# A change to a kernel

A Trainium2 kernel in raw Bass for eight cores. Each change is traced through the code before it is run; then its result is given, and at the end why.

## The inputs

From the reference program:

~~~python
kernel_name = 'mk_prb_d1_jaxref_1024_ba21f0'
def setup_inputs(seed: int = 0):
    np.random.seed(seed)
    _w = jnp.asarray
    def _L0_attn_setup():
        import jax, jax.numpy as jnp
        import numpy as np
        D_MODEL = 1024
        N_HEADS = 16
        HEAD_DIM = D_MODEL // N_HEADS
        ROPE_BASE = 10000.0
        def _rope_tables(T, dtype=jnp.float32):
            half = HEAD_DIM // 2
            inv_freq = 1.0 / ROPE_BASE ** (jnp.arange(0, HEAD_DIM, 2, dtype=jnp.float32) / HEAD_DIM)
            t = jnp.arange(T, dtype=jnp.float32)
            freqs = jnp.einsum('i,j->ij', t, inv_freq)
            return (jnp.cos(freqs).astype(dtype), jnp.sin(freqs).astype(dtype))
        def _apply_rotary(x, cos, sin):
            B, T, H, D = x.shape
            xr = x.reshape(B, T, H, D // 2, 2)
            x0, x1 = (xr[..., 0], xr[..., 1])
            c = cos[None, :, None, :]
            s = sin[None, :, None, :]
            out = jnp.stack([x0 * c - x1 * s, x0 * s + x1 * c], axis=-1)
            return out.reshape(B, T, H, D)
        key = jax.random.key(seed)
        ks = jax.random.split(key, 5)
        x = jax.random.normal(ks[0], (4, 1024, D_MODEL), dtype=jnp.float32)
        init = 1.0 / np.sqrt(D_MODEL)
        Wq = jax.random.uniform(ks[1], (D_MODEL, D_MODEL), jnp.float32, -init, init)
        Wk = jax.random.uniform(ks[2], (D_MODEL, D_MODEL), jnp.float32, -init, init)
        Wv = jax.random.uniform(ks[3], (D_MODEL, D_MODEL), jnp.float32, -init, init)
        Wo = jax.random.uniform(ks[4], (D_MODEL, D_MODEL), jnp.float32, -init, init)
        return {'x': x, 'Wq': Wq, 'Wk': Wk, 'Wv': Wv, 'Wo': Wo}
    _L0_attn_in = _L0_attn_setup()
    def _L0_ffn_setup():
        import jax, jax.numpy as jnp
        import numpy as np
        EMB_DIM = 1024
        HIDDEN = int(2 / 3 * 4 * EMB_DIM)
        NUM_EXPERTS = 8
        TOP_K = 2
        B, S = (4, 1024)
        key = jax.random.key(seed)
        ks = jax.random.split(key, 5)
        sc = 1.0 / np.sqrt(EMB_DIM)
        sh = 1.0 / np.sqrt(HIDDEN)
        return {'x': jax.random.normal(ks[0], (B, S, EMB_DIM), dtype=jnp.float32), 'Wg': jax.random.normal(ks[1], (NUM_EXPERTS, EMB_DIM), dtype=jnp.float32) * sc, 'W1': jax.random.normal(ks[2], (NUM_EXPERTS, HIDDEN, EMB_DIM), dtype=jnp.float32) * sc, 'W2': jax.random.normal(ks[3], (NUM_EXPERTS, HIDDEN, EMB_DIM), dtype=jnp.float32) * sc, 'W3': jax.random.normal(ks[4], (NUM_EXPERTS, EMB_DIM, HIDDEN), dtype=jnp.float32) * sh}
    _L0_ffn_in = _L0_ffn_setup()
    _d = {
        "L0_attn_x": _L0_attn_in["x"],
        "L0_attn_Wq": _L0_attn_in["Wq"],
        "L0_attn_Wk": _L0_attn_in["Wk"],
        "L0_attn_Wv": _L0_attn_in["Wv"],
        "L0_attn_Wo": _L0_attn_in["Wo"],
        "L0_ffn_Wg": _L0_ffn_in["Wg"],
        "L0_ffn_W1": _L0_ffn_in["W1"],
        "L0_ffn_W2": _L0_ffn_in["W2"],
        "L0_ffn_W3": _L0_ffn_in["W3"],
    }
    _x0 = _d["L0_attn_x"]
    _d["L0_attn_x"] = jax.random.normal(jax.random.fold_in(jax.random.key(seed), 1), (8, 2048, 1024), dtype=_x0.dtype)
    del _x0
    return _d
~~~

## The kernel

This version passes the check below. Parts that the changes do not touch are left out, as marked.

~~~python
import contextlib
import numpy as np
import concourse.bacc as bacc
import concourse.bass as bass
import concourse.mybir as mybir
from concourse.bass_utils import run_bass_kernel_spmd
F32 = mybir.dt.float32
BF16 = mybir.dt.bfloat16
I32 = mybir.dt.int32
AF = mybir.ActivationFunctionType
ALU = mybir.AluOpType
AX = mybir.AxisListType
T = 2048
D = 1024
KC = 8
NB = 16
NT = 4
NHP = 8
E = 8
HCH = 22
EPS = 1e-5
SCALE = 0.125
NBLK = 39
SLOTS = NBLK * 128
NPAIR = 20
NGRP = 5
HG = ((0, 6), (6, 12), (12, 17), (17, 22))
NQUAD = 10
NH = 8
NPT = 10
LAG = 2
# ... lines 32 to 39 stand in the diff
A_V = 98304
A_AO = 131584
A_W = 164352
A_PT = 180736
A_C1 = 190976
# ... lines 45 to 51 stand in the diff
A_W12 = (0, 112640)
A_W3 = ([145408 + c * 8192 for c in range(6)],
        [0, 8192, 16384, 24576, 112640, 120832])
A_SCR = 202752
A_HQ = (194560, 129024, 200704)
A_CMB = 145408
def n_ch(p):
    return (ORDER[p] + 4) // 4 if p < NB else 0
def groups_until(p, h):
    return sum(NH * n_ch(i) for i in range(p)) + h * n_ch(p)
def group_at(g):
    p = sum(groups_until(i, NH) <= g for i in range(NB))
    g -= groups_until(p, 0)
    return p, g // n_ch(p), g % n_ch(p)
def quad_blocks(q):
    return range(q * 4, min(q * 4 + 4, NBLK))
NPAIRS = HCH * NPAIR
NUNIT = 8 * NBLK
CH_HALF = sum(NH * n_ch(q) + 1 for q in range(NB))
GR_HALF = sum(NH * n_ch(q) for q in range(NB))
def build_nc():
    nc = bacc.Bacc("TRN2", target_bir_lowering=False)
    dt = nc.dram_tensor
    x_in = dt("x", [T, D], F32, kind="ExternalInput").ap()
    wqk_l = dt("wqk_l", [2, 128, 8192], F32, kind="ExternalInput").ap()
    wv_l = dt("wv_l", [128, 8192], F32, kind="ExternalInput").ap()
    wo_r = dt("wo_r", [NHP, 128, 1024], F32, kind="ExternalInput").ap()
    wg_r = dt("wg_r", [128, 64], F32, kind="ExternalInput").ap()
    w12_l = dt("w12_l", [HCH, KC, 128, 2048], F32, kind="ExternalInput").ap()
    w3_l = dt("w3_l", [2, HCH, 128, 4096], F32, kind="ExternalInput").ap()
# ... lines 82 to 86 left out
    out = dt("out", [T, D], F32, kind="ExternalOutput").ap()
    xg = dt("xg", [SLOTS, D], BF16).ap()
    hid_d = dt("hid_d", [HCH, 128, SLOTS], BF16).ap()
    y_d = [dt(f"y_d{h}", [SLOTS, 512], F32).ap() for h in range(2)]
    res_d = dt("res_d", [T, D], F32).ap()
    mr_d = dt("mr_d", [2 * NB, NH, 256], BF16).ap()
    w3_b = dt("w3_b", [2, HCH, 128, 4096], BF16).ap()
    with contextlib.ExitStack() as ctx:
# ... lines 95 to 97 left out
        def at(name, shape, dtype, off):
            return nc.alloc_sbuf_tensor_at(name, shape, dtype, offset=base + off)
        xn = at("xn", [128, KC * T], BF16, A_XN)
        xt = [at(f"xt{b}", [128, D], F32, A_QA + b * 4096) for b in range(NB)]
        xnr = at("xnr", [128, NB * D], BF16, A_AO)
        xnf = [at(f"xnf{i}", [128, D], F32, A_PT + i * 4096) for i in range(2)]
        zt = at("zt", [128, D], BF16, A_PT + 8192)
        rt = [at(f"rt{i}", [128, 136], F32, A_TMP + 6144 + i * 544) for i in range(12)]
        rcs = at("rcs", [128, 560], F32, A_TMP + 6144 + 6528)
        bns = at("bns", [128, NB * 12], F32, A_TMP + 6144 + 8768)
        lnst = at("lnst", [128, 128], F32, A_TMP + 6144 + 9536)
        wgr = at("wgr", [128, 64], F32, A_TMP + 6144 + 10048)
        cst = at("cst", [128, 512], F32, A_TMP)
        snt = at("snt", [128, 1024], F32, A_TMP + 2048)
        t1 = at("t1", [128, 1024], F32, A_TMP + 6144)
        t2 = at("t2", [128, 1024], F32, A_TMP + 10240)
        qkr = [at(f"qkr{i}", [128, 1024], BF16, A_TMP + 14336 + i * 2048) for i in range(2)]
        qa = at("qa", [128, NH * T], BF16, A_QA)
# ... lines 116 to 122 stand in the diff
        tri = at("tri_s", [128, 256], BF16, A_C1)
        i128f = at("i128f", [128, 128], F32, A_C1 + 512)
        cmx = at("cmx", [128, 128], F32, A_C1 + 1024)
        nm = at("nm", [128, 32], F32, A_C1 + 1536)
        rinv = at("rinv", [128, 8], F32, A_C1 + 1664)
        mrow = at("mrow", [8, 256], BF16, A_C1 + 1728)
        i128b = at("i128b", [128, 128], BF16, A_KEEP)
# ... lines 130 to 136 stand in the diff
        w12 = [[at(f"w12_{s}_{k}", [128, 2048], BF16, A_W12[s] + k * 4096) for k in range(KC)]
               for s in range(2)]
        sil = [at(f"sil{i}", [128, 256], F32, A_SCR + i * 1024) for i in range(2)]
        hid = [at(f"hid{i}", [128, 256], BF16, A_SCR + 2048 + i * 512) for i in range(4)]
        hst = [at(f"hst{i}", [128, 1024], BF16, A_SCR + 4096 + i * 2048) for i in range(2)]
        w3 = [[at(f"w3_{s}_{c}", [128, 4096], BF16, A_W3[s][c]) for c in range(6)]
              for s in range(2)]
        hq = [at(f"hq{i}", [128, 6 * 512], BF16, A_HQ[i]) for i in range(3)]
        yac = at("yac", [128, NBLK * 512], F32, A_XG)
        ya = [at(f"ya{i}", [128, 512], F32, 135168 + i * 2048) for i in range(2)]
        yb = [at(f"yb{i}", [128, 512], F32, 139264 + i * 2048) for i in range(2)]
        rb = [at(f"rb{i}", [128, 512], F32, (143360, 206848)[i]) for i in range(2)]
        ya2 = [at(f"yat{i}", [128, 512], F32, A_CMB + i * 2048) for i in range(8)]
        yb2 = [at(f"ybt{i}", [128, 512], F32, A_CMB + 16384 + i * 2048) for i in range(8)]
        rb2 = [at(f"rbt{i}", [128, 512], F32, A_CMB + 32768 + i * 2048) for i in range(8)]
        pp = en(nc.psum_tensor("pp", [128, 4096], F32))
        def sem(n):
            return en(nc.semaphore(n))
        c_i128f, c_tri, c_wgr, c_rc = sem("c_i128f"), sem("c_tri"), sem("c_wgr"), sem("c_rc")
# ... lines 156 to 164 stand in the diff
        d_w3 = (sem("d_w30"), sem("d_w31"))
        d_hq = [sem(f"d_hq{i}") for i in range(3)]
        d_y = sem("d_y")
        d_cv = [sem(f"d_cv{i}") for i in range(8)]
        d_g = (sem("d_g0"), sem("d_g1"))
        d_g2 = [sem(f"d_g2{i}") for i in range(8)]
        d_rb = (sem("d_rb0"), sem("d_rb1"))
        d_rb2 = [sem(f"d_rb2{i}") for i in range(8)]
        d_out = (sem("d_out0"), sem("d_out1"))
        d_out2 = [sem(f"d_out2{i}") for i in range(8)]
        g_zero, g_ones = sem("g_zero"), sem("g_ones")
        v_step = sem("v_step")
        v_var, v_xn, v_xnf = sem("v_var"), sem("v_xn"), sem("v_xnf")
        v_mask, v_dm, v_rt = sem("v_mask"), sem("v_dm"), sem("v_rt")
        a_sd, a_xnr, a_xn, a_e2 = sem("a_sd"), sem("a_xnr"), sem("a_xn"), sem("a_e2")
        p_xt, p_gate, p_rank = sem("p_xt"), sem("p_gate"), sem("p_rank")
        p_qk, p_qt, p_v, p_s1, p_s2, p_pv = (sem("p_qk"), sem("p_qt"), sem("p_v"), sem("p_s1"),
                                             sem("p_s2"), sem("p_pv"))
        v_rps, v_rp, v_mx, v_nm, v_ao = sem("v_rps"), sem("v_rp"), sem("v_mx"), sem("v_nm"), sem("v_ao")
        a_qt, a_v, a_ex, a_aot = sem("a_qt"), sem("a_v"), sem("a_ex"), sem("a_aot")
        p_aot, p_wo, v_wo = sem("p_aot"), sem("p_wo"), sem("v_wo")
        p_h, p_tp, a_sil, a_ev, v_hid = sem("p_h"), sem("p_tp"), sem("a_sil"), sem("a_ev"), sem("v_hid")
        p_y, v_y, v_cmb = sem("p_y"), sem("v_y"), sem("v_cmb")
        block = en(nc.Block())
        xn_kt = xn[:].rearrange("p (k t) -> p k t", k=KC)
        qa_ht = qa[:].rearrange("p (h t) -> p h t", h=NH)
        ka_ht = ka[:].rearrange("p (h t) -> p h t", h=NH)
        va_bh = va[:].rearrange("p (b h c) -> p b h c", b=NB, h=16)
        ao_bh = ao[:].rearrange("p (b h c) -> p b h c", b=NB, h=16)
        xgT_ks = xgT[:].rearrange("p (k t) -> p k t", k=KC)
        yac_jn = yac[:].rearrange("p (j n) -> p j n", j=NBLK)
        gate_ps = pp[:, 3584:3712]
# ... lines 197 to 202 stand in the diff
                    e.dma_start(xt[b][:], x_in[b * 128:(b + 1) * 128, :]).then_inc(d_x[g], 16)
                if g == 0:
                    e.dma_start(wgr[:], wg_r).then_inc(c_wgr, 16)
            e.dma_start(rcs[:], rc_in).then_inc(c_rc, 16)
            e.dma_start(cst[:], ct_in).then_inc(c_ct, 16)
            e.dma_start(snt[:], st_in).then_inc(c_st, 16)
            e.wait_ge(g_zero, 1)
            for j in range(NBLK):
                e.dma_start(xg[j * 128:(j + 1) * 128, :], zt[:]).then_inc(d_zero, 16)
            for half in range(2):
# ... lines 213 to 218 stand in the diff
                    e.wait_ge(d_mw, 16 * (half * NB + p + 1))
                    if half == 1 and p == 0:
                        e.wait_ge(d_qz, 16)
                    qb = ORDER[p]
                    e.dma_start(qa_ht[64:66, :, qb * 128:(qb + 1) * 128],
                                mr_d[half * NB + p].rearrange("h (r t) -> r h t", r=2)).then_inc(d_mr[p % 2], 16)
# ... lines 225 to 241 stand in the diff
                    w = min(1024, SLOTS - gi * 1024)
# ... lines 243 to 248 stand in the diff
                    e.wait_ge(d_cv[0], 16 * HG[0][1])
# ... lines 250 to 272 stand in the diff
                e.wait_ge(d_out2[i], 16 * 2)
        @block.gpsimd
        def _(e):
            e.memset(zt[:], 0.0).then_inc(g_zero, 1)
            e.dma_start(i128b[:], i128_in).then_inc(c_i128b, 16)
            e.dma_start(tri[:], tri_in).then_inc(c_tri, 16)
            for i in range(4):
                e.dma_start(wqk[:, i * 2048:(i + 1) * 2048],
                            wqk_l[0, :, i * 2048:(i + 1) * 2048]).then_inc(d_wqk, 16)
            e.wait_ge(v_xn, NB)
            e.wait_ge(a_xnr, NB)
            e.wait_ge(p_xt, NB)
            e.wait_ge(g_zero, 1)
            e.memset(qa[64:128, :].bitcast(F32), 0.0).then_inc(g_ones, 1)
            e.wait_ge(g_ones, 1)
            e.memset(ka[64:128, :].bitcast(F32), ONES2).then_inc(g_ones, 1)
            e.wait_ge(g_ones, 2)
# ... lines 290 to 304 stand in the diff
                e.dma_start(w3_b[h, c], w3_l[h, c]).then_inc(d_cv[h * 4 + gh], 16)
# ... lines 306 to 336 stand in the diff
                    e.wait_ge(p_h, NPAIR * (c - 1))
                for k in range(KC):
                    e.dma_start(w12[c % 2][k][:], w12_l[c, k]).then_inc(d_w12[c % 2], 16)
            e.wait_ge(d_y, 16 * NQUAD)
            e.wait_ge(a_ev, HCH * NGRP)
            for i in range(2):
                e.wait_ge(d_hst[i], 16 * HCH * NGRP // 2)
            for tb in range(NB):
                if tb >= 2:
                    e.wait_ge(d_out[tb % 2], 16 * (tb // 2))
                e.indirect_dma_start(ya[tb % 2][:], None, y_d[0][:, :], bass.IndirectOffsetOnAxis(
                    ap=slots[:, tb:tb + 1], axis=0)).then_inc(d_g[tb % 2], 16)
                e.indirect_dma_start(yb[tb % 2][:], None, y_d[0][:, :], bass.IndirectOffsetOnAxis(
                    ap=slots[:, NB + tb:NB + tb + 1], axis=0)).then_inc(d_g[tb % 2], 16)
            e.wait_ge(p_y, 7 * NBLK)
            e.wait_ge(d_y, 16 * 2 * NQUAD)
            for tb in range(NB):
                if tb >= 8:
# ... lines 355 to 360 left out
        def _(e):
            e.wait_ge(c_i128f, 16)
            e.wait_ge(c_wgr, 16)
            def gate(b):
                e.wait_ge(v_xnf, b + 1)
                for kc in range(KC):
                    r = e.matmul(pp[:, 3584 + b * 8:3592 + b * 8],
                                 xnf[b % 2][:, kc * 128:(kc + 1) * 128],
                                 wgr[:, kc * 8:(kc + 1) * 8], start=kc == 0, stop=kc == KC - 1)
                r.then_inc(p_gate, 1)
            for b in range(NB):
# ... lines 372 to 375 left out
                for kc in range(KC):
# ... lines 377 to 391 left out
            reg_e = [e.alloc_register(f"blk{i}") for i in range(NBLK)]
            e.wait_ge(a_xn, NB)
# ... lines 394 to 397 left out
            def head_transposes(half, b):
                m = half * NB + b
                e.wait_ge(v_rp, m + 1)
# ... lines 401 to 404 left out
                    r = e.transpose(tp[0:64, (i % 8) * 128:(i % 8 + 1) * 128],
                                    qkr[m % 2][:, i * 64:(i + 1) * 64], i128b[:])
                r.then_inc(p_qt, 1)
            def project_qk(half):
                e.wait_ge(d_wqk, 64 * (half + 1))
                for b in range(NB):
                    m = half * NB + b
                    if b >= 2:
                        e.wait_ge(v_rps, m - 1)
                    for n in range(2):
                        o = (m % 2) * 1024 + n * 512
                        for k in range(KC):
                            r = e.matmul(pp[:, o:o + 512],
                                         xn[:, k * T + b * 128:k * T + (b + 1) * 128],
                                         wqk[:, k * 1024 + n * 512:k * 1024 + (n + 1) * 512],
                                         start=k == 0, stop=k == KC - 1)
                    r.then_inc(p_qk, 1)
                    if b > 0:
# ... lines 423 to 429 stand in the diff
                    e.wait_ge(a_v, b - 1)
                for n in range(2):
                    o = (b % 2) * 1024 + n * 512
# ... lines 433 to 439 stand in the diff
                e.reg_load(reg_e[i], tab[0:1, i:i + 1])
            n1 = 0
            n2 = 0
            npv = 0
            e.wait_ge(g_ones, 3)
            e.wait_ge(a_v, NB)
            def scores(p, h, c):
                nonlocal n1
                q = ORDER[p]
                w = min(512, (q + 1) * 128 - c * 512)
                last = c == n_ch(p) - 1
                o = (n1 % 3) * 512
                if n1 >= 3:
                    e.wait_ge(v_mx, n1 - 2)
                r = e.matmul(pp[:, o:o + w], qa_ht[:, h, q * 128:(q + 1) * 128],
                             ka_ht[:, h, c * 512:c * 512 + w], start=True, stop=not last)
                if last:
# ... lines 457 to 524 left out
            e.wait_ge(d_wo, 16 * NHP)
            e.wait_ge(v_mx, 2 * CH_HALF)
            def rows_out(b):
                e.wait_ge(a_aot, b + 1)
                if b >= 2:
                    e.wait_ge(v_wo, 2 * (b - 1))
                for n in range(2):
                    o = (b % 2) * 1024 + n * 512
                    for hp in range(NHP):
                        r = e.matmul(pp[:, o:o + 512], aot[b % 2][:, hp * 128:(hp + 1) * 128],
                                     wo[hp][:, n * 512:(n + 1) * 512],
                                     start=hp == 0, stop=hp == NHP - 1)
                    r.then_inc(p_wo, 1)
            e.wait_ge(a_ex, 2 * GR_HALF)
            for b in range(NB):
                e.wait_ge(v_ao, 4 * NB)
                if b >= 2:
                    e.wait_ge(a_aot, b - 1)
                tp = pp[:, (4 + b % 2) * 512:(5 + b % 2) * 512].bitcast(BF16)
                for hp in range(NHP):
                    r = e.transpose(tp[:, hp * 128:(hp + 1) * 128],
                                    ao[:, b * D + hp * 128:b * D + (hp + 1) * 128], i128b[:])
                r.then_inc(p_aot, 1)
                if b > 0:
                    rows_out(b - 1)
# ... lines 550 to 556 stand in the diff
                if pi % 4 == 0 and g >= 2:
                    e.wait_ge(a_ev, g - 1)
                e.wait_ge(v_hid, n + 1)
                tp = pp[:, (4 + g % 2) * 512:(5 + g % 2) * 512].bitcast(BF16)
                for j in range(min(2, NBLK - pi * 2)):
                    o = (pi % 4) * 256 + j * 128
                    r = e.transpose(tp[:, o:o + 128], hid[n % 4][:, j * 128:(j + 1) * 128], i128b[:])
                r.then_inc(p_tp, 1)
            for n in range(NPAIRS):
                c, pi = n // NPAIR, n % NPAIR
                if pi == 0:
                    e.wait_ge(d_w12[c % 2], 16 * KC * (c // 2 + 1))
                if n >= 4:
# ... lines 570 to 575 stand in the diff
                    po = (n % 4) * 512 + j * 256
                    for k in range(KC):
                        r = e.matmul(pp[:, po:po + 256],
                                     xgT[:, k * SLOTS + i * 128:k * SLOTS + (i + 1) * 128],
                                     w12[c % 2][k][:, bass.ds(v, 256)],
                                     start=k == 0, stop=k == KC - 1)
                r.then_inc(p_h, 1)
                if n >= 2:
                    transposes(n - 2)
            transposes(NPAIRS - 2)
            transposes(NPAIRS - 1)
            e.wait_ge(a_ev, HCH * NGRP)
            e.wait_ge(v_hid, NPAIRS)
            for h in range(2):
                for gh, (c0, c1) in enumerate(HG):
                    s = h * 4 + gh
                    n_prev = sum(HG[t % 4][1] - HG[t % 4][0] for t in range(s % 2, s + 1, 2))
                    e.wait_ge(d_w3[s % 2], 16 * n_prev)
                    for q in range(NQUAD):
                        n_quad = s * NQUAD + q
                        e.wait_ge(d_hq[n_quad % 3], 16 * (n_quad // 3 + 1))
                        for i in quad_blocks(q):
                            u = s * NBLK + i
# ... lines 599 to 601 left out
                            for c in range(c1 - c0):
                                e.compute_val(v * 2 + (base + A_W3[s % 2][c]))
                            bank = u % 6
                            for c in range(c1 - c0):
                                ho = c * 512 + (i % 4) * 128
                                r = e.matmul(pp[:, bank * 512:(bank + 1) * 512],
                                             hq[n_quad % 3][:, ho:ho + 128],
                                             w3[s % 2][c][:, bass.ds(v, 512)],
                                             start=c == 0, stop=c == c1 - c0 - 1)
                            r.then_inc(p_y, 1)
        @block.scalar
        def _(e):
            def rows(b):
                e.wait_ge(v_xn, b + 1)
                e.copy(xnr[:, b * D:(b + 1) * D], xt[b][:]).then_inc(a_xnr, 1)
            def cols(b):
                e.wait_ge(v_xnf, b + 1)
                e.copy(xn_kt[:, :, b * 128:(b + 1) * 128],
                       xnf[b % 2][:].rearrange("p (k t) -> p k t", k=KC)).then_inc(a_xn, 1)
# ... lines 621 to 634 left out
            def head_evicts(half, b):
                m = half * NB + b
                e.wait_ge(p_qt, m + 1)
# ... lines 638 to 642 left out
            for half in range(2):
                if half == 1:
                    e.wait_ge(p_s2, GR_HALF)
                    e.wait_ge(p_s1, CH_HALF)
                for b in range(NB):
                    head_evicts(half, b)
                if half == 0:
                    for b in range(NB):
                        e.wait_ge(p_v, b + 1)
                        o = (b % 2) * 1024
                        e.copy(va_bh[:, b, :, 0:64],
                               pp[:, o:o + 1024].rearrange("p (h c) -> p h c", h=16)).then_inc(a_v, 1)
                for p in range(NB):
                    for h in range(NH):
                        for c in range(n_ch(p)):
                            w = min(512, (ORDER[p] + 1) * 128 - c * 512)
                            e.wait_ge(p_s2, n2 + 1)
                            if n2 >= NPT:
                                e.wait_ge(p_pv, n2 - NPT + 1)
# ... lines 662 to 673 stand in the diff
                if g >= 2:
                    e.wait_ge(d_hst[g % 2], 16 * (g // 2))
                tp = pp[:, (4 + g % 2) * 512:(5 + g % 2) * 512].bitcast(BF16)
                e.copy(hst[g % 2][:, 0:w], tp[:, 0:w]).then_inc(a_ev, 1)
            e.wait_ge(v_wo, 2 * NB)
            for n in range(NPAIRS):
                w = min(2, NBLK - (n % NPAIR) * 2)
                e.wait_ge(p_h, n + 1)
                if n >= 2:
                    e.wait_ge(v_hid, n - 1)
                hv = pp[:, (n % 4) * 512:(n % 4) * 512 + 512].rearrange("p (j s) -> p j s", j=2)
                e.activation(sil[n % 2][:].rearrange("p (j s) -> p j s", j=2)[:, 0:w, :],
                             hv[:, 0:w, 0:128], AF.Silu).then_inc(a_sil, 1)
                if n % 4 == 1 and n >= 5:
                    evict(n // 4 - 1)
            evict(HCH * NGRP - 1)
            def store_y(h, q):
                blks = quad_blocks(q)
                e.wait_ge(v_y, (h * 4 + 3) * NBLK + blks[-1] + 1)
# ... lines 693 to 729 stand in the diff
            for q in range(NQUAD):
                store_y(1, q)
            for tb in range(NB):
                e.wait_ge(v_cmb, NB + tb + 1)
                e.dma_start(out[tb * 128:(tb + 1) * 128, 512:1024], ya2[tb % 8][:]).then_inc(d_out2[tb % 8], 16)
                if tb < 8:
                    e.dma_start(rb2[tb][:], res_d[(tb + 8) * 128:(tb + 9) * 128, 512:1024]
                                ).then_inc(d_rb2[tb], 16)
        @block.vector
        def _(e):
            n_step = 0
            def step(r):
                nonlocal n_step
                n_step += 1
                r.then_inc(v_step, 1)
                e.wait_ge(v_step, n_step)
            mv = lnst[:, 0:32].rearrange("p (b s) -> p b s", s=2)
            def stats(g):
# ... lines 748 to 765 left out
            def gather_cols(b):
                e.wait_ge(p_xt, b + 1)
                if b >= 2:
                    e.wait_ge(p_gate, b - 1)
                    e.wait_ge(a_xn, b - 1)
# ... lines 771 to 788 left out
            e.wait_ge(p_gate, NB)
# ... lines 790 to 824 left out
            for ex in range(1, E):
                step(e.scalar_tensor_tensor(gt[:, 0:NBLK], rcs[0:1, 256:256 + NBLK], st8[0:1, 16 + ex:17 + ex],
                                            gt[:, 0:NBLK], ALU.is_ge, ALU.add))
            e.tensor_scalar(tab[0:1, 0:NBLK], gt[:, 0:NBLK], 256.0, None, ALU.mult).then_inc(v_rt, 1)
# ... lines 829 to 835 left out
            e.wait_ge(a_xn, NB)
            def rope(half):
                for b in range(NB):
# ... lines 839 to 844 left out
                    e.wait_ge(p_qk, m + 1)
# ... lines 846 to 852 left out
                    if m >= 2:
                        e.wait_ge(p_qt, m - 1)
                    e.tensor_tensor(qkr[m % 2][:], t1[:], t2[:], ALU.add).then_inc(v_rp, 1)
                    e.wait_ge(v_rp, m + 1)
# ... lines 857 to 873 left out
                e.wait_ge(p_s1, n1 + 1)
                if half * NB + p >= 1:
                    e.wait_ge(d_mw, 16 * (half * NB + p))
                step(e.tensor_copy(mrow[0:8, 0:128], pp[0:8, o:o + 128]))
                e.tensor_tensor(mrow[0:8, 128:256], pp[0:8, o:o + 128], mrow[0:8, 0:128],
                                ALU.subtract).then_inc(v_mx, 1)
                n1 += 1
            def attended(half, p, s):
                u = (half * NB + p) * 2 + s
                e.wait_ge(p_pv, half * GR_HALF + groups_until(p, s * 4 + 4))
                o = (6 + u % 2) * 512
                ps = pp[:, o:o + 260].rearrange("p (h c) -> p h c", h=4)
                ri = rinv[:, (u % 2) * 4:(u % 2) * 4 + 4]
                if u >= 2:
                    e.wait_ge(v_ao, u - 1)
                step(e.reciprocal(ri, ps[:, :, 64]))
                e.tensor_tensor(ao_bh[:, ORDER[p], half * 8 + s * 4:half * 8 + s * 4 + 4, :], ps[:, :, 0:64],
                                ri.unsqueeze(2).to_broadcast([128, 4, 64]),
                                ALU.mult).then_inc(v_ao, 1)
            for half in range(2):
                rope(half)
                for i in range(-AHEAD, NB):
                    p = i + AHEAD
                    for h in range(NH):
                        if p < NB:
                            maxima(p, h)
                        if h == 0 and 0 < p <= NB:
                            max_rows(half, p - 1)
                        if h == 2 and i > 0:
                            attended(half, i - 1, 1)
                        if h == 6 and i >= 0:
                            attended(half, i, 0)
                    if p < NB:
# ... lines 907 to 913 stand in the diff
                    k = b * 2 + n
# ... lines 915 to 921 stand in the diff
                e.wait_ge(a_sil, n + 1)
                if n >= 4:
                    e.wait_ge(p_tp, n - 3)
                hv = pp[:, (n % 4) * 512:(n % 4) * 512 + 512].rearrange("p (j s) -> p j s", j=2)
                e.tensor_tensor(hid[n % 4][:].rearrange("p (j s) -> p j s", j=2)[:, 0:w, :],
                                sil[n % 2][:].rearrange("p (j s) -> p j s", j=2)[:, 0:w, :],
                                hv[:, 0:w, 128:256], ALU.mult).then_inc(v_hid, 1)
            def combine(tb):
                p = tb % 2
                e.wait_ge(d_rb[p], 16 * (tb // 2 + 1))
                e.wait_ge(d_g[p], 32 * (tb // 2 + 1))
                step(e.scalar_tensor_tensor(ya[p][:], ya[p][:], gts[:, tb:tb + 1], rb[p][:],
                                            ALU.mult, ALU.add))
                e.scalar_tensor_tensor(ya[p][:], yb[p][:], gts[:, 16 + tb:17 + tb], ya[p][:],
                                       ALU.mult, ALU.add).then_inc(v_cmb, 1)
            n_cmb = 0
            for s in range(8):
                for i in range(NBLK):
                    u = s * NBLK + i
                    bank = u % 6
                    yj = yac[:, i * 512:(i + 1) * 512]
                    e.wait_ge(p_y, u + 1)
                    if s == 4:
                        e.wait_ge(d_y, 16 * NQUAD)
                    if s % 4 == 0:
                        e.tensor_copy(yj, pp[:, bank * 512:(bank + 1) * 512]).then_inc(v_y, 1)
                    else:
                        e.wait_ge(v_y, u - NBLK + 1)
# ... lines 950 to 954 left out
            for tb in range(NB):
# ... lines 956 to 960 left out
                e.scalar_tensor_tensor(ya2[p][:], yb2[p][:], gts[:, 16 + tb:17 + tb], ya2[p][:],
                                       ALU.mult, ALU.add).then_inc(v_cmb, 1)
# ... lines 963 to 967 left out
def kernel(L0_attn_x, L0_attn_Wq, L0_attn_Wk, L0_attn_Wv, L0_attn_Wo,
# ... lines 969 to 981 left out
    wv_l = _moving(Wv)
    wo_r = np.ascontiguousarray(Wo.T.reshape(8, 128, 1024))
    wg_r = np.ascontiguousarray(Wg.reshape(8, 8, 128).transpose(2, 1, 0).reshape(128, 64))
    HPAD = HCH * 128
    W1p = np.zeros((E, HPAD, D), np.float32)
    W1p[:, :2730] = W1
    W2p = np.zeros((E, HPAD, D), np.float32)
    W2p[:, :2730] = W2
    W3p = np.zeros((E, D, HPAD), np.float32)
    W3p[:, :, :2730] = W3
    w12 = np.stack([W1p, W2p], 0).reshape(2, E, HCH, 128, 8, 128)
    w12_l = np.ascontiguousarray(w12.transpose(2, 4, 5, 1, 0, 3)).reshape(HCH, 8, 128, 2048)
    w3_l = np.ascontiguousarray(
        W3p.reshape(E, 2, 512, HCH, 128).transpose(1, 3, 4, 0, 2)).reshape(2, HCH, 128, 4096)
# ... lines 996 to 1012 left out
    rc[:, 256:256 + NBLK] = np.arange(NBLK)[None, :]
    rc[:, 304:432] = np.triu(np.ones((128, 128)), 1)
    rc[:, 432:560] = 1.0
    shared = {
        "wqk_l": wqk_l, "wv_l": wv_l, "wo_r": wo_r, "wg_r": wg_r,
        "w12_l": w12_l, "w3_l": w3_l,
# ... lines 1019 to 1024 left out
~~~

## The check

Each version is built for the chip and then run in the instruction-level simulator with its race detector on. The run must end, and the outputs must be finite and agree with the reference within bounds. A version can fail by a data race, a semaphore race, a deadlock, NaN or inf, wrong values, a read of memory that it has not written, or a refusal by the build. The simulator fills memory that was never written with NaN and refuses most reads of bytes that still belong to an earlier tile.

## Change 1, to the kernel above

~~~diff
--- before.py
+++ after.py
@@ -32,8 +32,10 @@
 ONES2 = float(np.array([0x3F803F80], np.uint32).view(np.float32)[0])
 AHEAD = 3
 ORDER = (1, 3, 6, 9, 12, 15, 14, 13, 11, 10, 8, 7, 5, 4, 2, 0)
-NC_EARLY = 12
-NC_HALF = (0, 0, 1, 1, 1, 2, 1, 2, 1, 1, 1, 1, 1, 1, 0, 0)
+NC_EARLY = 8
+NC_MID = 9
+NC_HALF = ((0, 0, 1, 1, 1, 2, 1, 2, 1, 2, 1, 1, 1, 1, 0, 0),
+           (0, 0, 0, 0, 0, 2, 1, 2, 2, 1, 1, 1, 1, 1, 0, 0))
 A_XN = 0
 A_QA = 32768
 A_KA = 65536
@@ -45,7 +47,7 @@
 A_TMP = 193536
 A_KEEP = 211968
 A_END = 212800
-A_XW = 180736
+A_XW = (201216, 205312, 180736, 184832)
 A_RES = 188928
 A_AOT = 197120
 A_XG = 32768
@@ -116,7 +118,8 @@
         ka = at("ka", [128, NH * T], BF16, A_KA)
         va = at("va", [128, NB * 16 * 65], BF16, A_V)
         ao = at("ao", [128, NB * D], BF16, A_AO)
-        wv = at("wv", [128, 8192], BF16, A_AO)
+        wv = [at(f"wv{k}", [128, 1024], BF16, A_PT + k * 2048 if k < 5 else A_AO + (k - 5) * 2048)
+              for k in range(KC)]
         wqk = at("wqk", [128, 8192], BF16, A_W)
         wo = [at(f"wo{i}", [128, D], BF16, A_W + i * 2048) for i in range(NHP)]
         pt = [at(f"pt{i}", [128, 512], BF16, A_PT + i * 1024) for i in range(NPT)]
@@ -130,7 +133,7 @@
         gts = at("gts", [128, 64], F32, A_KEEP + 256)
         slots = at("slots", [128, 32], I32, A_KEEP + 512)
         tab = at("tab", [128, 40], I32, A_KEEP + 640)
-        xw = [at(f"xw{i}", [128, D], F32, A_XW + i * 4096) for i in range(2)]
+        xw = [at(f"xw{i}", [128, D], F32, A_XW[i]) for i in range(4)]
         rs = [at(f"rs{i}", [128, D], F32, A_RES + i * 4096) for i in range(2)]
         aot = [at(f"aot{i}", [128, D], BF16, A_AOT + i * 2048) for i in range(2)]
         xgT = at("xgT", [128, KC * SLOTS], BF16, A_XG)
@@ -156,9 +159,10 @@
         c_ct, c_st, c_i128b = sem("c_ct"), sem("c_st"), sem("c_i128b")
         d_x = [sem(f"d_x{g}") for g in range(4)]
         d_wqk, d_wv = sem("d_wqk"), sem("d_wv")
-        d_wo, d_zero, d_scat, d_xgT = sem("d_wo"), sem("d_zero"), sem("d_scat"), sem("d_xgT")
+        d_wo, d_zero, d_scat = sem("d_wo"), sem("d_zero"), sem("d_scat")
+        d_xgT = [sem(f"d_xgT{r}") for r in range(8)]
         d_mr, d_mw, d_qz = (sem("d_mr0"), sem("d_mr1")), sem("d_mw"), sem("d_qz")
-        d_xw = (sem("d_xw0"), sem("d_xw1"))
+        d_xw = [sem(f"d_xw{i}") for i in range(4)]
         d_res = (sem("d_res0"), sem("d_res1"))
         d_w12 = (sem("d_w120"), sem("d_w121"))
         d_hst = (sem("d_hst0"), sem("d_hst1"))
@@ -197,6 +201,14 @@
         rank_ps = pp[:, 3840:3976]
         @block.sync
         def _(e):
+            def load_hq(n_quad):
+                c0, c1 = HG[n_quad // NQUAD % 4]
+                q = n_quad % NQUAD
+                w = len(quad_blocks(q)) * 128
+                hv = hq[n_quad % 3][:].rearrange("p (c t) -> p c t", c=6)
+                e.dma_start(hv[:, 0:c1 - c0, 0:w],
+                            hid_d[c0:c1, :, q * 512:q * 512 + w].rearrange("c p t -> p c t")
+                            ).then_inc(d_hq[n_quad % 3], 16)
             e.dma_start(i128f[:], i128_in).then_inc(c_i128f, 16)
             for g in range(4):
                 for b in range(g * 4, g * 4 + 4):
@@ -213,6 +225,10 @@
                 if half == 1:
                     e.wait_ge(p_s2, GR_HALF)
                     e.dma_start(qa[64:66, :], qa[66:68, :]).then_inc(d_qz, 16)
+                    e.wait_ge(p_qt, 2 * NB)
+                    e.wait_ge(v_rp, 2 * NB)
+                    for b in range(2):
+                        e.dma_start(xw[b][:], x_in[b * 128:(b + 1) * 128, :]).then_inc(d_xw[b], 16)
                 for p in range(NB):
                     e.wait_ge(v_mx, half * CH_HALF + groups_until(p, NH) + n_ch(p + 1) + p + 1)
                     e.dma_start(mr_d[half * NB + p], mrow[:]).then_inc(d_mw, 16)
@@ -225,17 +241,11 @@
             e.wait_ge(p_pv, 2 * GR_HALF)
             e.wait_ge(d_scat, 16 * 2 * NB)
             e.wait_ge(v_ao, 4 * NB)
-            for b in range(2):
+            for b in range(2, 4):
                 e.dma_start(xw[b][:], x_in[b * 128:(b + 1) * 128, :]).then_inc(d_xw[b], 16)
             for r in range(8):
                 e.dma_start_transpose(xgT_ks[:, :, r * 624:(r + 1) * 624],
-                                      xg[r * 624:(r + 1) * 624, :]).then_inc(d_xgT, 16)
-            for b in range(NB):
-                e.wait_ge(v_wo, 2 * (b + 1))
-                e.dma_start(res_d[b * 128:(b + 1) * 128, :], rs[b % 2][:]).then_inc(d_res[b % 2], 16)
-                if b + 2 < NB:
-                    e.dma_start(xw[b % 2][:],
-                                x_in[(b + 2) * 128:(b + 3) * 128, :]).then_inc(d_xw[b % 2], 16)
+                                      xg[r * 624:(r + 1) * 624, :]).then_inc(d_xgT[r], 16)
             for c in range(HCH):
                 for gi in range(NGRP):
                     g = c * NGRP + gi
@@ -243,6 +253,15 @@
                     e.wait_ge(a_ev, g + 1)
                     e.dma_start(hid_d[c, :, gi * 1024:gi * 1024 + w],
                                 hst[g % 2][:, 0:w]).then_inc(d_hst[g % 2], 16)
+                if c == 10:
+                    for i in range(2):
+                        e.wait_ge(d_hst[i], 16 * (((c + 1) * NGRP + 1 - i) // 2))
+                    load_hq(0)
+                if c == HCH - 2:
+                    e.wait_ge(p_h, NPAIR * (HCH - 1))
+                    e.wait_ge(d_cv[1], 16 * (HG[1][1] - HG[1][0]))
+                    for cc in range(4):
+                        e.dma_start(w3[1][cc][:], w3_b[0, HG[1][0] + cc]).then_inc(d_w3[1], 16)
                 if c == 2:
                     e.wait_ge(d_res[0], 16 * NB // 2)
                     e.wait_ge(d_res[1], 16 * NB // 2)
@@ -250,23 +269,17 @@
                     for cc in range(HG[0][1]):
                         e.dma_start(w3[0][cc][:], w3_b[0, cc]).then_inc(d_w3[0], 16)
             e.wait_ge(p_h, NPAIRS)
-            e.wait_ge(d_hst[0], 16 * HCH * NGRP // 2)
-            e.wait_ge(d_hst[1], 16 * HCH * NGRP // 2)
-            e.wait_ge(d_xgT, 16 * 8)
-            n_quad = 0
-            for h in range(2):
-                for c0, c1 in HG:
-                    for q in range(NQUAD):
-                        w = len(quad_blocks(q)) * 128
-                        ring = n_quad % 3
-                        if n_quad >= 3:
-                            po = n_quad - 3
-                            e.wait_ge(p_y, (po // NQUAD) * NBLK + min((po % NQUAD) * 4 + 4, NBLK))
-                        hv = hq[ring][:].rearrange("p (c t) -> p c t", c=6)
-                        e.dma_start(hv[:, 0:c1 - c0, 0:w],
-                                    hid_d[c0:c1, :, q * 512:q * 512 + w].rearrange("c p t -> p c t")
-                                    ).then_inc(d_hq[ring], 16)
-                        n_quad += 1
+            e.wait_ge(p_tp, NPAIRS)
+            for r in range(8):
+                e.wait_ge(d_xgT[r], 16)
+            for n_quad in range(1, 8 * NQUAD):
+                if n_quad == 3 * NQUAD:
+                    e.wait_ge(d_hst[0], 16 * HCH * NGRP // 2)
+                    e.wait_ge(d_hst[1], 16 * HCH * NGRP // 2)
+                if n_quad >= 3:
+                    po = n_quad - 3
+                    e.wait_ge(p_y, (po // NQUAD) * NBLK + min((po % NQUAD) * 4 + 4, NBLK))
+                load_hq(n_quad)
             for i in range(2):
                 e.wait_ge(d_out[i], 16 * 8)
             for i in range(8):
@@ -290,15 +303,16 @@
             e.memset(va_bh[:, :, :, 64], 1.0).then_inc(g_ones, 1)
             e.wait_ge(v_rt, 1)
             e.wait_ge(d_zero, 16 * NBLK)
+            e.wait_ge(p_gate, NB)
             for b in range(NB):
                 for k in range(2):
                     e.indirect_dma_start(
                         xg[:, :], bass.IndirectOffsetOnAxis(ap=slots[:, k * NB + b:k * NB + b + 1], axis=0),
                         xnr[:, b * D:(b + 1) * D], None).then_inc(d_scat, 16)
-            e.wait_ge(d_scat, 16 * 2 * NB)
-            for i in range(4):
-                e.dma_start(wv[:, i * 2048:(i + 1) * 2048],
-                            wv_l[:, i * 2048:(i + 1) * 2048]).then_inc(d_wv, 16)
+                e.wait_ge(d_scat, 16 * 2 * (b + 1))
+                if b == 2:
+                    for k in range(KC):
+                        e.dma_start(wv[k][:], wv_l[:, k * 1024:(k + 1) * 1024]).then_inc(d_wv, 16)
             def cast_w3(m):
                 h, c = m // HCH, m % HCH
                 gh = sum(c >= c1 for _, c1 in HG)
@@ -306,31 +320,33 @@
             m = 0
             for half in range(2):
                 if half == 0:
-                    for _ in range(NC_EARLY):
-                        cast_w3(m)
-                        m += 1
                     e.wait_ge(p_qk, NB)
                     for i in range(4):
                         e.dma_start(wqk[:, i * 2048:(i + 1) * 2048],
                                     wqk_l[1, :, i * 2048:(i + 1) * 2048]).then_inc(d_wqk, 16)
+                    for _ in range(NC_EARLY):
+                        cast_w3(m)
+                        m += 1
                 else:
                     e.wait_ge(p_s2, GR_HALF)
-                    for _ in range(2 * HCH - NC_EARLY - 2 * sum(NC_HALF)):
+                    for _ in range(NC_MID):
                         cast_w3(m)
                         m += 1
+                    e.wait_ge(p_qk, 2 * NB)
+                    e.wait_ge(p_v, NB)
                 for p in range(NB):
-                    if NC_HALF[p] > 0:
+                    if half == 1 or NC_HALF[half][p] > 0:
                         pm = min(p + 2, NB - 1)
                         e.wait_ge(d_mr[pm % 2], 16 * (half * NB // 2 + pm // 2 + 1))
-                    for _ in range(NC_HALF[p]):
+                    if half == 1 and p == 2:
+                        for i in range(NHP):
+                            e.dma_start(wo[i][:], wo_r[i]).then_inc(d_wo, 16)
+                    if half == 1 and p in (3, 4):
+                        for k in range((p - 3) * 4, (p - 2) * 4):
+                            e.dma_start(w12[0][k][:], w12_l[0, k]).then_inc(d_w12[0], 16)
+                    for _ in range(NC_HALF[half][p]):
                         cast_w3(m)
                         m += 1
-            e.wait_ge(p_qk, 2 * NB)
-            e.wait_ge(p_v, NB)
-            for i in range(NHP):
-                e.dma_start(wo[i][:], wo_r[i]).then_inc(d_wo, 16)
-            for k in range(KC):
-                e.dma_start(w12[0][k][:], w12_l[0, k]).then_inc(d_w12[0], 16)
             e.wait_ge(p_wo, 2 * NB)
             for c in range(1, HCH):
                 if c >= 2:
@@ -423,7 +439,7 @@
                         head_transposes(half, b - 1)
                 head_transposes(half, NB - 1)
             project_qk(0)
-            e.wait_ge(d_wv, 64)
+            e.wait_ge(d_wv, 16 * KC)
             e.wait_ge(v_rps, NB)
             for b in range(NB):
                 if b >= 2:
@@ -433,7 +449,7 @@
                     for k in range(KC):
                         r = e.matmul(pp[:, o:o + 512],
                                      xn[:, k * T + b * 128:k * T + (b + 1) * 128],
-                                     wv[:, k * 1024 + n * 512:k * 1024 + (n + 1) * 512],
+                                     wv[k][:, n * 512:(n + 1) * 512],
                                      start=k == 0, stop=k == KC - 1)
                 r.then_inc(p_v, 1)
             for i in range(NBLK):
@@ -550,7 +566,6 @@
             rows_out(NB - 1)
             e.wait_ge(v_wo, 2 * NB)
             e.wait_ge(a_aot, NB)
-            e.wait_ge(d_xgT, 16 * 8)
             def transposes(n):
                 c, pi = n // NPAIR, n % NPAIR
                 g = n // 4
@@ -570,6 +585,8 @@
                     e.wait_ge(v_hid, n - 3)
                 for j in range(min(2, NBLK - pi * 2)):
                     i = pi * 2 + j
+                    if c == 0:
+                        e.wait_ge(d_xgT[((i + 1) * 128 - 1) // 624], 16)
                     v = e.snap(reg_e[i], min_val=0, max_val=1792)
                     for k in range(KC):
                         e.compute_val(v * 2 + (base + A_W12[c % 2] + k * 4096))
@@ -662,12 +679,21 @@
                             o = (3 + n2 % 3) * 512
                             e.activation(pt[n2 % NPT][:, 0:w], pp[:, o:o + w], AF.Exp).then_inc(a_ex, 1)
                             n2 += 1
+            def rows_done(b):
+                e.wait_ge(v_wo, 2 * (b + 1))
+                e.dma_start(res_d[b * 128:(b + 1) * 128, :], rs[b % 2][:]).then_inc(d_res[b % 2], 16)
+                if b + 4 < NB:
+                    e.dma_start(xw[b % 4][:],
+                                x_in[(b + 4) * 128:(b + 5) * 128, :]).then_inc(d_xw[b % 4], 16)
             for b in range(NB):
                 e.wait_ge(p_aot, b + 1)
                 if b >= 2:
                     e.wait_ge(p_wo, 2 * (b - 1))
                 tp = pp[:, (4 + b % 2) * 512:(5 + b % 2) * 512].bitcast(BF16)
                 e.copy(aot[b % 2][:], tp).then_inc(a_aot, 1)
+                if b > 0:
+                    rows_done(b - 1)
+            rows_done(NB - 1)
             def evict(g):
                 w = min(1024, SLOTS - (g % NGRP) * 1024)
                 e.wait_ge(p_tp, g * 4 + 4)
@@ -693,37 +719,39 @@
                 e.dma_start(y_d[h][blks[0] * 128:(blks[-1] + 1) * 128, :]
                             .rearrange("(j p) n -> p j n", p=128),
                             yac_jn[:, blks[0]:blks[-1] + 1, :]).then_inc(d_y, 16)
-            def load_w3(i):
+            def load_w3(i, cc):
                 h, (c0, c1) = i // 4, HG[i % 4]
-                e.wait_ge(d_cv[i], 16 * (c1 - c0))
-                for cc in range(c0, c1):
-                    e.dma_start(w3[i % 2][cc - c0][:], w3_b[h, cc]).then_inc(d_w3[i % 2], 16)
+                if cc < c1 - c0:
+                    e.wait_ge(d_cv[i], 16 * (c1 - c0))
+                    e.dma_start(w3[i % 2][cc][:], w3_b[h, c0 + cc]).then_inc(d_w3[i % 2], 16)
+            def res_half(tb):
+                e.dma_start(rb[tb % 2][:], res_d[tb * 128:(tb + 1) * 128, 0:512]).then_inc(d_rb[tb % 2], 16)
+            def out_half(tb):
+                e.wait_ge(v_cmb, tb + 1)
+                e.dma_start(out[tb * 128:(tb + 1) * 128, 0:512], ya[tb % 2][:]).then_inc(d_out[tb % 2], 16)
             e.wait_ge(p_h, NPAIRS)
+            for cc in range(4, 6):
+                load_w3(1, cc)
             e.wait_ge(a_ev, HCH * NGRP)
             for i in range(2):
                 e.wait_ge(d_hst[i], 16 * HCH * NGRP // 2)
-            load_w3(1)
-            for i in range(2, 5):
-                e.wait_ge(p_y, (i - 1) * NBLK)
-                load_w3(i)
-            for q in range(NQUAD):
-                store_y(0, q)
-            e.wait_ge(p_y, 4 * NBLK)
-            load_w3(5)
-            for tb in range(NB):
-                if tb == 8:
-                    e.wait_ge(p_y, 5 * NBLK)
-                    load_w3(6)
-                if tb >= 2:
-                    e.wait_ge(v_cmb, tb - 1)
-                    e.dma_start(out[(tb - 2) * 128:(tb - 1) * 128, 0:512],
-                                ya[tb % 2][:]).then_inc(d_out[tb % 2], 16)
-                e.dma_start(rb[tb % 2][:], res_d[tb * 128:(tb + 1) * 128, 0:512]).then_inc(d_rb[tb % 2], 16)
-            for tb in (14, 15):
-                e.wait_ge(v_cmb, tb + 1)
-                e.dma_start(out[tb * 128:(tb + 1) * 128, 0:512], ya[tb % 2][:]).then_inc(d_out[tb % 2], 16)
-            e.wait_ge(p_y, 6 * NBLK)
-            load_w3(7)
+            for s in range(1, 7):
+                if s in (4, 5):
+                    for tb in (0, 1) if s == 4 else ():
+                        res_half(tb)
+                for i in range(NBLK):
+                    if i % 5 == 0 and i <= 25:
+                        e.wait_ge(p_y, s * NBLK + i)
+                        load_w3(s + 1, i // 5)
+                    if s == 3 and i % 4 == 3:
+                        store_y(0, i // 4)
+                    if s in (4, 5) and i >= 13 and (i - 13) * 2 % 7 < 2:
+                        tb = (s - 4) * 8 + (i - 13) * 2 // 7
+                        out_half(tb)
+                        if tb + 2 < NB:
+                            res_half(tb + 2)
+                if s == 3:
+                    store_y(0, NQUAD - 1)
             e.wait_ge(p_y, 7 * NBLK)
             for tb in range(8):
                 e.dma_start(rb2[tb][:], res_d[tb * 128:(tb + 1) * 128, 512:1024]).then_inc(d_rb2[tb], 16)
@@ -907,7 +935,7 @@
                         neg_max(p)
                 attended(half, NB - 1, 1)
             for b in range(NB):
-                e.wait_ge(d_xw[b % 2], 16 * (b // 2 + 1))
+                e.wait_ge(d_xw[b % 4], 16 * (b // 4 + 1))
                 if b >= 2:
                     e.wait_ge(d_res[b % 2], 16 * (b // 2))
                 for n in range(2):
@@ -915,7 +943,7 @@
                     o = (b % 2) * 1024 + n * 512
                     e.wait_ge(p_wo, k + 1)
                     e.tensor_tensor(rs[b % 2][:, n * 512:(n + 1) * 512],
-                                    xw[b % 2][:, n * 512:(n + 1) * 512],
+                                    xw[b % 4][:, n * 512:(n + 1) * 512],
                                     pp[:, o:o + 512], ALU.add).then_inc(v_wo, 1)
             for n in range(NPAIRS):
                 w = min(2, NBLK - (n % NPAIR) * 2)
~~~

### Trace

1. The diff, in order:
 - `NC_EARLY`, `NC_MID`, `NC_HALF`: the schedule of w3 casts.
 - `A_XW`, `xw`, `d_xw`: four scattered buffers and four semaphores.
 - `wv`: eight tiles, five in `A_PT` and three in `A_AO`.
 - `d_xgT`: eight semaphores, waited per block in chunk 0.
 - sync: `load_hq`, early xw loads, early hq(0), early w3[1] tiles; row stores leave this queue.
 - gpsimd: `p_gate` wait, a scatter wait per block, wv loaded at `b == 2`, wo and w12[0] moved into half 1.
 - scalar: `rows_done`; `load_w3` per tile, interleaved with stores and output halves.
 - vector: xw indices modulo 4.

2. Do the casts still total 44? Half 0 sums to 15 and half 1 to 12; 8 + 15 + 9 + 12 = 44 = 2·HCH. Every `d_cv` count is reached.

3. Early xw. xw0 is bytes 201216..205312 and xw1 is 205312..209408. They lie over t1 (199680..203776), t2 (203776..207872) and qkr0 (207872..209920). Could rope of half 1 still use them? Sync waits `v_rp` 32, the last add reading t1 and t2, and `p_qt` 32, the last transpose reading qkr. aot ends at 201216. Neither count needs a sync action of half 1, since rope and projection precede the half-1 scores. No overlap in time and no cycle appears.

4. xw ring. Row b waits `16 * (b // 4 + 1)`. Rows 0 to 3 come from sync; row 4 is issued in `rows_done(0)` after `v_wo` 2, when both halves of xw0 have been read and the first load has been waited for. Row 15 is loaded in `rows_done(11)`. At b = 5 scalar copies aot, then waits `v_wo` 10; PE's `rows_out(4)` needs `a_aot` 5, already there, and vector needs `d_res` of row 2, stored two trips earlier. The tail `rows_done(15)` follows `rows_out(15)`. This closes without deadlock.

5. xgT. Block 4 ends at row 639, so it asks for r = 1, and r = 0 was already waited for by blocks 0 to 3. Block 38 asks for 4991 // 624 = 7. Later chunks inherit those waits in PE order.

6. Early hq(0). It occupies 194560..200704, over rs1 and aot. `d_res` was waited for at c == 2, and `a_ev` of chunk 10 follows all row work on PE. Stores so far number 55: 28 even and 27 odd, and the formula gives (56 // 2, 55 // 2) = (28, 27). Chunks 0 to 5 of hid_d are therefore landed.

7. Early w3[1][0..3] is at bytes 0..32768, over w12[0]. Chunk 20 is the last user of slot 0, and `p_h` 420 covers it. The remaining two tiles, over w12[1], wait `p_h` NPAIRS. PE waits for 96 on `d_w3[1]`, being 4 + 2 loads. Refill s + 1 waits `p_y` of at least s·39, so the group that used the slot is finished.

8. Scalar's second phase. `(i - 13) * 2 % 7 < 2` holds at i = 13, 17, 20, 24, 27, 31, 34, 38, giving tb 0 to 7 and then 8 to 15. store_y(0, q) runs at i = 3, 7, ..., 35 and once after, ten in all. Vector's combine schedule is left out, so its alignment with these trips is not decided here.

9. wo and w12[0] in half 1. gpsimd has waited `p_qk` 32 and `p_v` 16 before the loop, so wqk and xn are free.

10. wv destination. wv0..4 fill 180736..190976, over xnf and zt. `d_zero` covers zt, and `p_gate` covers PE's reads of xnf. Scalar's `cols` also reads xnf, with `a_xn`; gpsimd has no printed wait on 16 of these. Vector's `a_xn` NB wait stands after `v_rt`. An `a_e2` chain in the left-out lines may order it, so this stays undecided. wv5..7 fill 131584..137728, which is xnr blocks 0, 1 and 2; `wait_ge(d_scat, 96)` at b == 2 has landed their scatters. That part closes.

11. What did the removed `wait_ge(d_scat, 16 * 2 * NB)` before wv guard besides wv? xnr and ao both start at `A_AO`, and block b of each is the same 2048 bytes. In the old order all 32 scatters landed, then wv loaded, `d_wv` released PE's value projection, then `a_v`, scores, `p_pv` and finally vector's ao write. Hence every ao write came after every scatter read.

12. Now wv is issued after only six scatters. Scatters for b = 3..15 follow it on the gpsimd queue. Does `d_wv` still imply them? No: they are issued after wv, and the Trainium skill's DMA page says that only a completion semaphore orders DMAs.

13. Another chain to half 0's ao writes is sought. Printed waiters on `d_scat` are gpsimd itself and sync before xgT, which is after `p_pv` 2·GR_HALF. gpsimd's later signals in half 0 are `d_wqk` for half 1, first needed by `project_qk(1)`, and `d_cv`, needed far later. `g_ones` 3 precedes the scatters. Sync's half-0 mr_d loop waits only on `v_mx` and `d_mw`. PE's value projection waits `d_wv`, `v_rps`, `a_v`; scores wait `g_ones`, `a_v`, `v_mx`.

14. `attended` is printed whole: it waits `p_pv` and `v_ao`, then writes `ao_bh[:, ORDER[p], half * 8 + ...]`. At p = 0 the block is 1, whose scatters are covered. At p = 1 the block is 3: bytes 131584 + 6144 onward, columns 0..511. The scatter for b = 3 reads `xnr[:, 3*D:4*D]`, the same bytes. Its completion is seen by gpsimd alone, and no printed path carries it to vector during half 0. Blocks 6, 9, 12 and 15 stand the same way. If a scatter were late, the row sent to xg would hold attention output.

15. Can a left-out line close it? PE lines 457 to 524 and some vector lines are not shown; the earlier kernel needed no such wait there, and none is visible. Buffers and counts elsewhere close. The most definite fault is the unordered pair of the b ≥ 3 scatter reads of xnr and the half-0 ao writes, with the xnf read as a weaker second of the same class. The forecast is a data race, tempered by the unseen lines.

Verdict before the run: it fails with a data race (chance of passing: 32 in 100).

### Result

The version failed with a data race.

~~~text
RaceCondition: Single-core race (core 0)
WRITE(wv2_98) without proper synchronization with prior op READ(xnf1_68) which is Activation instruction #36, but this WRITE is only synchronized with Activation instructions through #35. The current op is SDMA packets on SWDGE queue 0 (qPoolDynamic) engines 0,1,2,3,4,5,6,7,8,9,10,11,12,13,14,15 (#14 on engine 0).
Prior Instruction I-44725 : ACT TensorCopy wait:S[v_xnf]>=16 out=[dt.bfloat16@xn_49_set+1920:[[16384, 128], [2048, 8], [1, 128]]] in=[dt.float32@xnf1_68_set:[[1024, 128], [1, 1024]]]  update:S[a_xn]++1
Current Instruction I-884 :  PL DMACopy out=[dt.bfloat16@wv2_98_set:[[1024, 128], [1, 1024]]] in=[dt.float32@wv_l_set+2048:[[8192, 128], [1, 1024]]] queue=qPoolDynamic mode=Copy oob_is_err=True cce_op=AluOpType.bypass single_packet=False ant_dge_precooked=False  update:S[d_wv]+=16
~~~

## Trying a fix

Step 10 left this open: ACT I-44725, `cols` for block 15, reads xnf1 as Activation #36, while the wv2 load, PL I-884, is ordered only through #35. The pool queue needs `a_xn` at NB. Steps 12 to 14 name the sibling, scatter reads against ao writes, mended in `attended` too.

~~~diff
--- before.py
+++ after.py
@@ -305,4 +305,5 @@
             e.wait_ge(d_zero, 16 * NBLK)
             e.wait_ge(p_gate, NB)
+            e.wait_ge(a_xn, NB)
             for b in range(NB):
                 for k in range(2):
@@ -908,4 +909,5 @@
                 n1 += 1
             def attended(half, p, s):
+                e.wait_ge(d_scat, 16 * 2 * NB)
                 u = (half * NB + p) * 2 + s
                 e.wait_ge(p_pv, half * GR_HALF + groups_until(p, s * 4 + 4))
~~~

`a_xn` 16 covers every `cols` read before wv is issued, and `d_scat` 512 on vector orders all 32 scatter reads before any ao write. Neither wait should close a cycle: `cols` waits only on `v_xnf`, and the scatters need nothing from attention. No buffer moves. The remaining risk is a second fault hidden so far, above all in the unseen combine schedule against scalar's `out_half` trips. Chance of passing: 80 in 100.

The patched version passed the check.

The pass bears out `a_xn`: gpsimd now waits for all 16 copies before it issues wv, a cure in the simulator; the patched version was not run on a chip. The `d_scat` wait in `attended` was not tested alone, so its need is not proven. Its first call asks for all 32 scatters although ao block 1 needs only its own two, which gives up some permitted overlap; the later calls add nothing. No other printed place needs mending.

## Why change 1 failed

A load into reused bytes must be ordered, by a wait, an explicit drain or a chain of these, after the completion of every earlier access to them by an engine or by a DMA of another queue. The Trainium skill's architecture page gives the rule: engines run in parallel and are ordered only by semaphores. Before the change wv lay in `A_AO`, and `A_PT` passed from xnf to the pt tiles.

For the scatters the rule is that of step 12; the full `d_scat` wait before wv protected ao as step 11 traces.

A chip has the same missing order on xnf, so newly loaded value weights could be copied into xn in place of the last block's activations; the routing steps and the six scatters before the load probably leave the copy time to finish, but nothing guarantees it.

The trace in hindsight. The reported pair is the one that step 10 left undecided and step 15 then ranked as "a weaker second"; the deciding step for the forecast was 14, on xnr against ao. So the predicted outcome was reached by another fault than the one put first, though no printed line closes that one either, and the patched version adds a wait for each.

Step 10's doubt, "An `a_e2` chain in the left-out lines may order it", is settled by the message: no chain, printed or left out, orders the load after the last copy. gpsimd's wait for `a_xnr` NB carries it as far as Activation #35, which is the copy of `rows` for block 15. Step 15's doubt about left-out lines is not settled, since no run had the `a_xn` wait alone. Step 8 left the unseen combine schedule undecided; the passing run shows no fault there in the simulator. Steps 10, 12 and 14 hold.

To carry over. When a load is moved onto bytes of another buffer, list every engine and DMA that accesses the old buffer and find, for each, a wait, an explicit drain or a chain of these that orders the load after its completion; and when a full wait before that load is loosened, check what later writers relied on it.
